# A change to a kernel

A Trainium2 kernel in Tile for eight cores. Each change is traced through the code before it is run; then its result is given, and at the end why.

## The inputs

From the reference program:

~~~python
kernel_name = 'mk_conv_preact_d2_conv_nhwc1024_r4_c8eeff'
~~~

The reference program's inputs, by name, type and shape, before any split over the cores:

~~~text
x: bfloat16 [32, 16, 16, 256]
L0_conv_Wq: bfloat16 [256, 256]
L0_conv_Wk: bfloat16 [256, 256]
L0_conv_Wv: bfloat16 [256, 256]
L0_conv_bv: bfloat16 [256]
L0_conv_Wo: bfloat16 [256, 256]
L0_conv_bo: bfloat16 [256]
L0_conv_logit_scale: bfloat16 [16, 1, 1]
L0_conv_cpb_w1: bfloat16 [128, 2]
L0_conv_cpb_b1: bfloat16 [128]
L0_conv_cpb_w2: bfloat16 [16, 128]
L1_conv_w_qkv0: bfloat16 [256, 768]
L1_conv_w_out0: bfloat16 [256, 256]
L1_conv_w_qkv1: bfloat16 [256, 768]
L1_conv_w_out1: bfloat16 [256, 256]
~~~

## The kernel

This version passes the check below.

~~~python
import math
from contextlib import ExitStack
import numpy as np
import ml_dtypes
from concourse.kernels.custom_comms.operand import get_peer_info
from concourse.libnrt import ArmIdentity
from concourse import mybir
import concourse.bass as bass
F32 = mybir.dt.float32
BF = mybir.dt.bfloat16
AF = mybir.ActivationFunctionType
ALU = mybir.AluOpType
NI = 4
SKEW = 3
P2P = (2, 3)
NODE = 128
PAS = {a.logical: a.pa for a in (ArmIdentity(i, n=NODE) for i in range(NODE))}
SAFE = 4.0
def input_shard_spec():
    return {"x": (("core_a", "core_b", "hbm"), None, None, None)}
def _consts():
    p = np.arange(128)
    cols = {}
    parts = []
    n = 0
    def add(name, a):
        nonlocal n
        full = np.zeros((128, a.shape[1]), np.float32)
        full[: a.shape[0]] = a
        cols[name] = (n, a.shape[1])
        n += a.shape[1]
        parts.append(full)
    q = np.arange(128)
    w, r, c = q // 64, (q // 8) % 8, q % 8
    src = r * 16 + (8 * w + c + 4) % 16
    P1 = np.zeros((128, 128))
    P1[src, q] = 1
    add("P1", P1)
    add("ident", np.eye(128))
    add("P2", P1.T)
    ss = np.zeros((128, 2, 32))
    for ch in range(2):
        for j in range(32):
            ss[:, ch, j] = (j % 16) == ch * 8 + p // 16
    add("ss", ss.reshape(128, 64))
    bd = ((p[:, None] % 32) // 16 == np.arange(32)[None, :] // 16) / 16.0
    add("bd", bd)
    vm = np.zeros((128, 2, 256))
    for s in range(2):
        vm[:, s, :] = (((p // 16) % 2) == s)[:, None]
    add("vm", vm.reshape(128, 512))
    m = np.zeros((16, 16), np.int32)
    cnt = 0
    for hs in ((0, -8), (-8, -4), (-4, None)):
        for ws in ((0, -8), (-8, -4), (-4, None)):
            m[hs[0] : hs[1], ws[0] : ws[1]] = cnt
            cnt += 1
    m = m.reshape(2, 8, 2, 8).transpose(0, 2, 1, 3).reshape(2, 2, 64)
    wm = np.zeros((2, 64, 2, 64))
    for t in range(2):
        for ww in range(2):
            wm[ww, :, t, :] = m[t, ww][:, None] == m[t, ww][None, :]
    add("wm", wm.reshape(128, 128))
    bi = np.zeros((64, 2, 2, 128))
    hc = p // 16
    for ch in range(2):
        for par in range(2):
            for j in range(32):
                bi[j, ch, par] = (hc + ch * 8 == j % 16) & (hc % 2 == par)
        for j in range(16):
            bi[32 + j, ch, 0] = hc + ch * 8 == j
    add("bi", bi.reshape(64, 512))
    add("one2", np.ones((2, 128)))
    qd = ((q // 8) % 8 // 4) * 2 + (q % 8) // 4
    ga = np.zeros((128, 128))
    for g in range(4):
        for ww in range(2):
            ga[32 * g + 8 * ww] = w == ww
            for k in range(4):
                ga[32 * g + 8 * ww + 1 + k] = (w == ww) & (qd == k)
    add("ga", ga)
    cb = np.concatenate(parts, 1).astype(ml_dtypes.bfloat16)
    grp = (p[:, None] // 8 == p[None, :] // 8).astype(np.float32)
    G = grp / 8.0
    v = np.arange(7, -8, -1, dtype=np.float32) / 7 * 8.0
    f = np.sign(v) * np.log2(np.abs(v) + 1.0) / 3.0
    f = np.broadcast_to(f, (128, 15))
    mk = np.zeros((128, 4))
    for k in range(2):
        mk[:, k] = (p // 16) % 2 == k
        mk[:, 2 + k] = (p // 32) % 2 == k
    cf = np.concatenate([G, mk], 1).astype(np.float32)
    f = np.array(f, np.float32)
    pen = np.zeros((128, 2, 4, 64))
    qd = qd[:64]
    for t in range(2):
        for ww in range(2):
            for k in range(4):
                ok = wm[ww, np.argmax(qd == k), t, :]
                for g in range(4):
                    pen[32 * g + 8 * ww + 1 + k, t] = (ok - 1) * 4096.0
    pen = pen.reshape(128, 512).astype(ml_dtypes.bfloat16)
    return cb, cols, cf, pen, f
def kernel(tc, ins, outs):
    nc = tc.nc
    out = outs[0]
    x = ins["x"]
    cb_np, cols, cf_np, pen_np, f_np = _consts()
    cb_d = nc.inline_tensor(cb_np, name="cb_tab")
    cf_d = nc.inline_tensor(cf_np, name="cf_tab")
    f_d = nc.inline_tensor(f_np, name="f_tab")
    pen_d = nc.inline_tensor(pen_np, name="pen_tab")
    with ExitStack() as es:
        const = es.enter_context(tc.sbuf_pool(name="const", bufs=1))
        big = es.enter_context(tc.sbuf_pool(name="big", bufs=1))
        wk = es.enter_context(tc.sbuf_pool(name="wk", bufs=1))
        sm = es.enter_context(tc.sbuf_pool(name="sm", bufs=8))
        ps = es.enter_context(tc.psum_pool(name="ps", bufs=4))
        pS = es.enter_context(tc.psum_pool(name="pS", bufs=1))
        x_sb = const.tile([128, NI, 2, 256], BF, name="x_sb")
        cb = const.tile([128, cb_np.shape[1]], BF, name="cb")
        cf = const.tile([128, cf_np.shape[1]], F32, name="cf")
        w4 = const.tile([128, 4, 2, 256], BF, name="w4")
        xf = x.rearrange("b h w c -> (h w) b c")
        def ld_x(eng, dst, b0, b1, part):
            if part == 0:
                eng.dma_start(out=dst[:, b0:b1, 0, :], in_=xf[64:192, b0:b1])
            elif part == 1:
                eng.dma_start(out=dst[0:64, b0:b1, 1, :], in_=xf[192:256, b0:b1])
            else:
                eng.dma_start(out=dst[64:128, b0:b1, 1, :], in_=xf[0:64, b0:b1])
        def ld_w(eng, dst, i):
            nm_ = ["Wq", "Wk", "Wv", "Wo"][i]
            eng.dma_start(out=dst[:, i, :, :], in_=ins["L0_conv_" + nm_].rearrange("(a p) i -> p a i", p=128))
        def ld_small(engs, small):
            ls, w1, b1, w2, f15 = small
            engs[0].dma_start(out=w1[:], in_=ins["L0_conv_cpb_w1"][:, :])
            engs[1].dma_start(out=b1[:], in_=ins["L0_conv_cpb_b1"].rearrange("(p o) -> p o", o=1))
            engs[0].dma_start(out=f15[:], in_=f_d[:, :])
            engs[2].dma_start(out=ls[0:16, :], in_=ins["L0_conv_logit_scale"].rearrange("h a b -> h (a b)"))
            engs[3].dma_start(out=w2[:], in_=ins["L0_conv_cpb_w2"][:, :])
        def small_tiles(pool, tag):
            return [
                pool.tile([p, n], dt, name=nm_, tag=nm_ if tag is None else f"{tag}{nm_}")
                for p, n, nm_, dt in (
                    (16, 1, "ls", BF),
                    (128, 2, "w1", BF),
                    (128, 1, "b1", BF),
                    (16, 128, "w2", BF),
                    (128, 15, "f15", F32),
                )
            ]
        tc.mark_branch_hint_location("row_maxima", "LikelyTaken", [mybir.EngineType.PE])
        small = small_tiles(const, None)
        lsr = const.tile([1, 16], BF, name="lsr")
        bv = const.tile([128, 2], BF, name="bv")
        bo = const.tile([1, 256], BF, name="bo")
        nc.sync.dma_start(out=lsr[:], in_=ins["L0_conv_logit_scale"].rearrange("h a b -> (a b) h"))
        nc.scalar.dma_start(out=cb[:, 0:256], in_=cb_d[:, 0:256])
        ld_x(nc.sync, x_sb, 0, 1, 0)
        ld_x(nc.scalar, x_sb, 0, 1, 1)
        ld_x(nc.sync, x_sb, 0, 1, 2)
        nc.scalar.preload_act_table_set("natural_log_exp_and_others")
        ld_small([nc.gpsimd, nc.gpsimd, nc.gpsimd, nc.gpsimd], small)
        nc.gpsimd.dma_start(out=cf[:], in_=cf_d[:, :])
        ld_w(nc.sync, w4, 0)
        ld_w(nc.scalar, w4, 1)
        for i in range(3):
            ld_x(nc.sync, x_sb, 1, 2, i)
        ld_w(nc.scalar, w4, 2)
        nc.sync.dma_start(out=cb[:, 256:], in_=cb_d[:, 256:])
        for i in range(3):
            ld_x(nc.sync, x_sb, 2, NI, i)
        ld_w(nc.sync, w4, 3)
        nc.gpsimd.dma_start(out=bv[:], in_=ins["L0_conv_bv"].rearrange("(c p) -> p c", p=128))
        nc.gpsimd.dma_start(out=bo[:], in_=ins["L0_conv_bo"].rearrange("(o c) -> o c", o=1))
        wqkv = const.tile([128, 2, 2, 768], BF, name="wqkv")
        wout = const.tile([128, 2, 2, 256], BF, name="wout")
        for i in range(2):
            nc.sync.dma_start(out=wqkv[:, i, :, :], in_=ins[f"L1_conv_w_qkv{i}"].rearrange("(k p) o -> p k o", p=128))
        for i in range(2):
            nc.sync.dma_start(out=wout[:, i, :, :], in_=ins[f"L1_conv_w_out{i}"].rearrange("(k p) o -> p k o", p=128))
        class K:
            pass
        def views(cb, cf, x, w4, small):
            def C(name):
                o, n = cols[name]
                return cb[:, o : o + n]
            K.ident, K.P1, K.P2, K.bd, K.one2, K.ga = C("ident"), C("P1"), C("P2"), C("bd"), C("one2"), C("ga")
            K.ssm = C("ss").rearrange("p (c j) -> p c j", c=2)
            K.vm = C("vm").rearrange("p (s c) -> p s c", s=2)
            K.wm = C("wm").rearrange("p (t n) -> p t n", t=2)
            K.bi = C("bi").rearrange("p (c a n) -> p c a n", c=2, a=2)
            K.G1, K.mq = cf[:, 0:128], cf[:, 130:132]
            K.x, K.w4 = x, w4
            K.ls, K.w1, K.b1, K.w2, K.f15 = small
        wz = const.tile([128, 512], BF, name="wz")
        nc.vector.memset(wz[:], 0.0)
        pw = ps.tile([128, 512], F32, name="pw", tag="mm")
        for i in range(5):
            nc.tensor.matmul(pw[:], wz[:, 0:128], wz[:], start=True, stop=True)
        epsb = const.tile([128, 1], F32, name="epsb")
        nc.vector.memset(epsb[:], 1e-5)
        c40 = const.tile([128, 1], F32, name="c40")
        nc.vector.memset(c40[:], 40.0)
        marks = {}
        m8 = const.tile([128, 1], F32, name="m8")
        nc.vector.memset(m8[:], -8.0)
        lsf = const.tile([64, 1], F32, name="lsf")
        nc.vector.memset(lsf[:], 8.0 * math.log(2.0))
        nm = const.tile([128, NI, 512], BF, name="nm")
        nc.vector.memset(nm[:], 0.0)
        lmax = const.tile([1, 1], F32, name="lmax")
        nc.vector.tensor_reduce(lmax[:], lsr[:], axis=mybir.AxisListType.X, op=ALU.max)
        flag = const.tile([1, 1], mybir.dt.int32, name="flag")
        nc.vector.tensor_scalar(flag[:], lmax[:], SAFE, None, op0=ALU.is_gt)
        wT = const.tile([128, 2, 4, 256], BF, name="wT")
        def weight_T(i):
            pt = ps.tile([128, 2, 256], BF, name="pt", tag="mm")
            for k in range(2):
                for a in range(2):
                    nc.tensor.transpose(pt[:, k, a * 128 : (a + 1) * 128], K.w4[:, i, a, k * 128 : (k + 1) * 128], K.ident)
            if i % 2:
                nc.scalar.copy(wT[:, :, i, :], pt[:])
            else:
                nc.vector.tensor_copy(wT[:, :, i, :], pt[:])
        E = const.tile([128, 4, 2, 4, 64], BF, name="E")
        th = const.tile([128, 16, 64], F32, name="th")
        def log_scale():
            nc.vector.tensor_scalar(
                lsf[0:16, :], K.ls[:], math.log(100.0), 8.0 * math.log(2.0), op0=ALU.min, op1=ALU.add
            )
        def setup_sigma(loop=False):
            w1f = const.tile([128, 3], F32, name="w1f", tag="w1f")
            nc.vector.tensor_copy(w1f[:, 0:2], K.w1[:])
            nc.vector.tensor_copy(w1f[:, 2:3], K.b1[:])
            pre = const.tile([128, 15, 15], F32, name="pre", tag="pre")
            pre2 = const.tile([128, 15, 15], F32, name="pre2", tag="pre2")
            nc.vector.tensor_scalar(
                pre[:], K.f15[:].unsqueeze(2).to_broadcast([128, 15, 15]), w1f[:, 0:1], w1f[:, 2:3], op0=ALU.mult, op1=ALU.add
            )
            nc.vector.scalar_tensor_tensor(
                pre2[:], K.f15[:].unsqueeze(1).to_broadcast([128, 15, 15]), w1f[:, 1:2], pre[:], op0=ALU.mult, op1=ALU.add
            )
            hT = const.tile([128, 8, 15, 8], BF, name="hT", tag="hT")
            for cn in range(8):
                if cn % 2:
                    nc.scalar.activation(hT[:, cn], pre2[:, :, 7 - cn : 15 - cn], AF.Relu)
                else:
                    nc.vector.tensor_scalar_max(hT[:, cn], pre2[:, :, 7 - cn : 15 - cn], 0.0)
            w2p = ps.tile([128, 16], BF, name="w2p", tag="mm")
            nc.tensor.transpose(w2p[:], K.w2[:], K.ident[0:16, 0:16])
            w2T = const.tile([128, 16], BF, name="w2T", tag="w2T")
            nc.vector.tensor_copy(w2T[:], w2p[:])
            yield
            thv = th[:].rearrange("p (g c a) n -> p c g a n", g=4, c=2)
            if loop:
                with tc.For_i(0, 8, 1) as rn:
                    hs = wk.tile([128, 8, 8, 8], BF, name="hs", tag="B1")
                    nc.vector.tensor_copy(hs[:], hT[:, :, bass.ds(7 - rn, 8), :])
                    pb = ps.tile([128, 8, 16], F32, name="pb", tag="mm")
                    for cn in range(8):
                        for w in range(2):
                            nc.tensor.matmul(
                                pb[w * 64 : w * 64 + 64, cn, :],
                                hs[:, cn].rearrange("p a b -> p (a b)"),
                                w2T[:],
                                start=True,
                                stop=True,
                            )
                    for c in range(2):
                        nc.vector.tensor_scalar(
                            thv[:, c, :, :, bass.ds(rn * 8, 8)],
                            pb[:].rearrange("p n (c g a) -> p c g a n", c=2, g=4)[:, c],
                            -40.0,
                            40.0,
                            op0=ALU.max,
                            op1=ALU.add,
                        )
            for half in range(0 if loop else 2):
                pb = ps.tile([128, 32, 16], F32, name="pb", tag="mm")
                for nn in range(32):
                    n = half * 32 + nn
                    rn, cn = n // 8, n % 8
                    lt = hT[:, cn, 7 - rn : 15 - rn, :].rearrange("p a b -> p (a b)")
                    for w in range(2):
                        marks["pb"] = nc.tensor.matmul(pb[w * 64 : w * 64 + 64, nn, :], lt, w2T[:], start=True, stop=True)
                for c in range(2):
                    nc.scalar.activation(
                        thv[:, c, :, :, half * 32 : half * 32 + 32],
                        pb[:].rearrange("p n (c g a) -> p c g a n", c=2, g=4)[:, c],
                        AF.Relu,
                        bias=c40[:],
                    )
            yield
            yield
            yield
            with ExitStack() as order:
                if not loop:
                    order.enter_context(tc.issue_after(marks["a"].ins))
                for hv in [slice(0, 16)] if loop else [slice(0, 8), slice(8, 16)]:
                    thf = th[:, hv].rearrange("p h n -> p (h n)")
                    nc.scalar.activation(thf, thf, AF.Exp, scale=-1.0, bias=c40[:])
                    nc.scalar.activation(thf, thf, AF.Ln, bias=1.0)
                    nc.scalar.activation(thf, thf, AF.Exp, scale=-1.0)
        def setup_E():
            yield from setup_sigma()
            e0 = const.tile([128, 4, 4, 64], BF, name="e0")
            for hv in (slice(0, 2), slice(2, 4)):
                nc.scalar.activation(
                    e0[:, hv].rearrange("p g c n -> p (g c n)"),
                    th[:, hv.start * 4 : hv.stop * 4].rearrange("p h n -> p (h n)"),
                    AF.Exp,
                    scale=16.0,
                    bias=m8[:],
                )
                for g in range(hv.start, hv.stop):
                    for t in range(2):
                        nc.gpsimd.tensor_tensor(
                            E[:, g, t], e0[:, g], K.wm[:, t].unsqueeze(1).to_broadcast([128, 4, 64]), op=ALU.mult
                        )
            yield
        xc = const.tile([128, NI, 2, 256], F32, name="xc")
        def setup_c():
            bvb = const.tile([128, 2, 128], BF, name="bvb")
            nc.gpsimd.tensor_copy(bvb[:], bv[:].unsqueeze(2).to_broadcast([128, 2, 128]))
            cp = ps.tile([128, 256], F32, name="cp", tag="mm")
            for k in range(2):
                nc.tensor.matmul(cp[:], bvb[:, k, :], wT[:, k, 3, :], start=(k == 0), stop=False)
            nc.tensor.matmul(cp[:], K.one2[0:1, :], bo[:], start=False, stop=True)
            cs = const.tile([128, 256], F32, name="cs")
            nc.scalar.copy(cs[:], cp[:])
            for i in range(NI):
                nc.gpsimd.tensor_add(xc[:, i], x_sb[:, i], cs[:].unsqueeze(1).to_broadcast([128, 2, 256]))
        vaug = [const.tile([128, 2, 16, 17], BF, name=f"vaug{i}") for i in range(NI)]
        every = big.tile([128, NI, 8, 512], BF, name="every")
        o_all = big.tile([128, NI, 2, 256], BF, name="o_all")
        def group_norm_T(src_tok, perm, b):
            pt = ps.tile([128, 2, 256], BF, name="pt2", tag="mm")
            for k in range(2):
                for t in range(2):
                    nc.tensor.transpose(
                        pt[:, k, t * 128 : (t + 1) * 128], src_tok[:, t, k * 128 : (k + 1) * 128], perm
                    )
            xT = wk.tile([128, 2, 256], BF, name="xT", tag=f"A{b}")
            nc.vector.tensor_copy(xT[:], pt[:])
            yield
            st = sm.tile([128, 2, 6], F32, name="st")
            ag = sm.tile([128, 2, 2], F32, name="ag")
            sv = sm.tile([128, 2, 1], F32, name="sv")
            for k in range(2):
                nc.vector.bn_stats(st[:, k], xT[:, k, :])
            for k in range(2):
                nc.vector.bn_aggr(ag[:, k], st[:, k])
            nc.vector.tensor_mul(sv[:], ag[:, :, 0:1], ag[:, :, 0:1])
            nc.vector.tensor_add(ag[:, :, 1:2], ag[:, :, 1:2], sv[:])
            gp = ps.tile([128, 2, 2], F32, name="gp", tag="mm")
            with ExitStack() as order:
                if "pb" in marks:
                    order.enter_context(tc.issue_after(marks.pop("pb").ins))
                nc.tensor.matmul(gp[:].rearrange("p a b -> p (a b)"), K.G1, ag[:].rearrange("p a b -> p (a b)"), start=True, stop=True)
            yield
            mm = sm.tile([128, 2], F32, name="mm_")
            m2 = sm.tile([128, 2], F32, name="m2")
            a = sm.tile([128, 2], F32, name="a")
            nc.scalar.copy(mm[:], gp[:, :, 0])
            nc.scalar.square(m2[:], gp[:, :, 0])
            nc.vector.tensor_sub(m2[:], gp[:, :, 1], m2[:])
            nc.scalar.activation(m2[:], m2[:], AF.Ln, bias=epsb[:])
            marks["a"] = nc.scalar.activation(a[:], m2[:], AF.Exp, scale=-0.5)
            xn = wk.tile([128, 2, 256], BF, name="xn", tag=f"B{b}")
            for k in range(2):
                nc.vector.tensor_scalar(
                    xn[:, k, :], xT[:, k, :], mm[:, k : k + 1], a[:, k : k + 1], op0=ALU.subtract, op1=ALU.mult
                )
            yield
            return xn
        def values(b, xn):
            va = vaug[b]
            pv = ps.tile([128, 2, 256], F32, name="pv", tag="mm")
            for t in range(2):
                for k in range(2):
                    nc.tensor.matmul(
                        pv[:, t, :], xn[:, k, t * 128 : (t + 1) * 128], wT[:, k, 2, :], start=(k == 0), stop=(k == 1)
                    )
            nc.scalar.copy(va[:, :, :, 0:16], pv[:].rearrange("p t (h e) -> p t h e", h=16))
        def front(b, with_v, xi):
            xn = yield from group_norm_T(xi, K.P1, b)
            qk = wk.tile([128, 2, 2, 256], BF, name="qk", tag=f"F{b}")
            for i in range(2):
                pq = ps.tile([128, 2, 256], F32, name="pq", tag="mm")
                for mch in range(2):
                    for k in range(2):
                        nc.tensor.matmul(
                            pq[:, mch, :], wT[:, k, i, mch * 128 : (mch + 1) * 128], xn[:, k, :], start=(k == 0), stop=(k == 1)
                        )
                nc.scalar.copy(qk[:, i], pq[:])
            sq = wk.tile([128, 2, 2, 256], BF, name="sq", tag=f"G{b}")
            for i in range(2):
                (nc.gpsimd if with_v and b else nc.vector).tensor_mul(sq[:, i], qk[:, i], qk[:, i])
            yield
            if with_v:
                values(b, xn)
                yield
            if b == 0 and with_v:
                log_scale()
            pss = ps.tile([64, 256], F32, name="pss", tag="mm")
            for i in range(2):
                for k in range(2):
                    nc.tensor.matmul(pss[i * 32 : i * 32 + 32, :], K.ssm[:, k, :], sq[:, i, k, :], start=(k == 0), stop=(k == 1))
            r = wk.tile([64, 256], BF, name="r", tag=f"R{b}")
            rl = wk.tile([64, 256], F32, name="rl", tag=f"D{b}")
            nc.vector.tensor_scalar_max(rl[:], pss[:], 1e-24)
            nc.scalar.activation(rl[:], rl[:], AF.Ln, scale=65536.0)
            nc.scalar.activation(r[:], rl[:], AF.Exp, scale=-0.5, bias=lsf[:])
            yield
            qh = wk.tile([128, 2, 2, 256], BF, name="qh", tag=f"G{b}")
            kh = wk.tile([128, 2, 256], BF, name="kh", tag=f"C{b}")
            prk = ps.tile([128, 2, 256], F32, name="prk", tag="mm")
            for c in range(2):
                nc.tensor.matmul(prk[:, c, :], K.bi[32:48, c, 0, :], r[32:48, :], start=True, stop=True, tile_position=(32, 0))
            nc.vector.tensor_mul(kh[:], qk[:, 1], prk[:])
            for c in range(2):
                prq = ps.tile([128, 2, 256], F32, name="prq", tag="mm")
                for a in range(2):
                    nc.tensor.matmul(prq[:, a, :], K.bi[0:16, c, a, :], r[0:16, :], start=True, stop=True, tile_position=(0, 0))
                nc.vector.tensor_mul(qh[:, c], qk[:, 0, c, :].unsqueeze(1).to_broadcast([128, 2, 256]), prq[:])
            yield
            S = [pS.tile([128, 2, 2, 2, 64], F32, name=f"S{g}") for g in range(4)]
            if with_v:
                for g in range(4):
                    nc.tensor.matmul(
                        S[g][:].rearrange("p t c a n -> p (t c a n)"),
                        K.ga[g * 32 : g * 32 + 32, :],
                        nm[g * 32 : g * 32 + 32, b, :],
                        start=True,
                        stop=False,
                        tile_position=(g * 32, 0),
                    )
            for c in range(2):
                for t in range(2):
                    for w in range(2):
                        o = t * 128 + w * 64
                        for g in range(4):
                            last = nc.tensor.matmul(
                                S[g][w * 64 : w * 64 + 64, t, c],
                                kh[g * 32 : g * 32 + 32, c, o : o + 64],
                                qh[g * 32 : g * 32 + 32, c, :, o : o + 64],
                                start=not with_v,
                                stop=not with_v or c + t == 2,
                                tile_position=(g * 32, w * 64),
                            )
            if with_v and b == 0:
                marks["S"] = last
            yield
            return S
        def layer0(b):
            S = yield from front(b, True, K.x[:, b])
            va = vaug[b]
            pe = wk.tile([128, 4, 512], BF, name="pe", tag=f"I{b}")
            P = wk.tile([128, 4, 2, 2, 2, 64], BF, name="P", tag=f"H{b}")
            for g in range(4):
                nc.scalar.activation(pe[:, g], S[g][:].rearrange("p t c a n -> p (t c a n)"), AF.Exp)
                nc.vector.tensor_mul(
                    P[:, g].rearrange("p t c a n -> p (t c a n)"), pe[:, g], E[:, g].rearrange("p t c n -> p (t c n)")
                )
            yield
            osb = wk.tile([128, 2, 256], BF, name="osb", tag=f"A{b}")
            for t in range(2):
                po = ps.tile([128, 16, 17], F32, name="po", tag="mm")
                for g in range(4):
                    for c in range(2):
                        for a in range(2):
                            h = c * 8 + g * 2 + a
                            for w in range(2):
                                sl = slice(w * 64, w * 64 + 64)
                                nc.tensor.matmul(
                                    po[sl, h, :],
                                    P[sl, g, t, c, a, :],
                                    va[sl, t, h, :],
                                    start=True,
                                    stop=True,
                                    tile_position=(w * 64, w * 64),
                                )
                rec = sm.tile([128, 16, 1], F32, name="rec")
                nc.vector.reciprocal(rec[:], po[:, :, 16:17])
                nc.vector.tensor_mul(
                    osb[:, t, :].rearrange("p (h e) -> p h e", h=16), po[:, :, 0:16], rec[:].to_broadcast([128, 16, 16])
                )
            yield
            pT = ps.tile([128, 2, 256], BF, name="pT", tag="mm")
            for t in range(2):
                for k in range(2):
                    nc.tensor.transpose(pT[:, k, t * 128 : (t + 1) * 128], osb[:, t, k * 128 : (k + 1) * 128], K.P2)
            oT = wk.tile([128, 2, 256], BF, name="oT", tag=f"B{b}")
            nc.vector.tensor_copy(oT[:], pT[:])
            yield
            pz = ps.tile([128, 2, 256], F32, name="pz", tag="mm")
            for t in range(2):
                for k in range(2):
                    nc.tensor.matmul(
                        pz[:, t, :], oT[:, k, t * 128 : (t + 1) * 128], wT[:, k, 3, :], start=(k == 0), stop=(k == 1)
                    )
            x1 = wk.tile([128, 2, 256], BF, name="x1", tag=f"J{b}")
            nc.vector.tensor_add(x1[:], pz[:], xc[:, b])
            yield
            return x1
        def layer1(b, x1):
            xr = yield from group_norm_T(x1, K.ident, b)
            xcl = wk.tile([128, 2, 256], BF, name="xcl", tag=f"C{b}")
            nc.gpsimd.tensor_copy(
                xcl[:].rearrange("p k (j i) -> p k j i", j=16), xr[:].rearrange("p k (i j) -> p k j i", j=16)
            )
            order = [(1, xr), (0, xcl)]
            qm = wk.tile([128, 2, 4, 256], BF, name="qm", tag=f"F{b}")
            kv = wk.tile([128, 2, 2, 512], BF, name="kv", tag=f"G{b}")
            km = wk.tile([128, 2, 2, 8, 2, 32], BF, name="km", tag=f"I{b}")
            for br, xn in order:
                for t in range(2):
                    pk = ps.tile([128, 512], F32, name="pk", tag="mm")
                    for k in range(2):
                        nc.tensor.matmul(
                            pk[:], xn[:, k, t * 128 : (t + 1) * 128], wqkv[:, br, k, 256:768], start=(k == 0), stop=(k == 1)
                        )
                    nc.scalar.copy(kv[:, br, t, :], pk[:])
                    nc.gpsimd.tensor_mul(
                        km[:, br, t],
                        kv[:, br, t, 0:256].rearrange("p (h e) -> p h e", h=8).unsqueeze(2).to_broadcast([128, 8, 2, 32]),
                        K.vm[:, :, 0:32].unsqueeze(1).to_broadcast([128, 8, 2, 32]),
                    )
                yield
                for hh in range(2):
                    pq = ps.tile([128, 2, 256], F32, name="pq1", tag="mm")
                    for hq in range(2):
                        for k in range(2):
                            nc.tensor.matmul(
                                pq[:, hq, :], wq2[:, br, k, hh * 2 + hq, :], xn[:, k, :], start=(k == 0), stop=(k == 1)
                            )
                    for s in range(2):
                        nc.scalar.activation(
                            qm[:, br, hh * 2 : hh * 2 + 2].rearrange("p h (i s j) -> p h i s j", s=2, j=16)[:, :, :, s, :],
                            pq[:].rearrange("p h (i s j) -> p h i s j", s=2, j=16)[:, :, :, s, :],
                            AF.Copy,
                            scale=K.mq[:, s : s + 1],
                        )
                yield
            M = [pS.tile([128, 2, 2, 4, 32], F32, name=f"M{g}", tag=f"S{g}") for g in range(4)]
            for br, xn in order:
                for t in range(2):
                    for hq in range(4):
                        for hp in range(2):
                            h = hq * 2 + hp
                            for g in range(4):
                                sl = slice(g * 32, g * 32 + 32)
                                nc.tensor.matmul(
                                    M[g][hp * 64 : hp * 64 + 64, br, t, hq],
                                    km[sl, br, t, h].rearrange("p s e -> p (s e)"),
                                    kv[sl, br, t, 256 + h * 32 : 288 + h * 32],
                                    start=True,
                                    stop=True,
                                    tile_position=(g * 32, hp * 64),
                                )
                yield
            Ms = wk.tile([128, 4, 2, 2, 4, 32], BF, name="Ms", tag=f"H{b}")
            for g in range(4):
                nc.vector.tensor_mul(
                    Ms[:, g].rearrange("p b t c e -> p (b t c) e"),
                    M[g][:].rearrange("p b t c e -> p (b t c) e"),
                    K.bd.unsqueeze(1).to_broadcast([128, 16, 32]),
                )
            yield
            oTs = [None, None]
            for br, xn in order:
                pO = ps.tile([128, 2, 256], F32, name="pO", tag="mm")
                for g in range(4):
                    for t in range(2):
                        o = t * 128 + g * 32
                        for hq in range(4):
                            for hp in range(2):
                                cg = (hq % 2) * 2 + hp
                                sl = slice(hp * 64, hp * 64 + 64)
                                nc.tensor.matmul(
                                    pO[cg * 32 : cg * 32 + 32, hq // 2, o : o + 32],
                                    Ms[sl, g, br, t, hq, :],
                                    qm[sl, br, hq, o : o + 32],
                                    start=True,
                                    stop=True,
                                    tile_position=(hp * 64, cg * 32),
                                )
                oT = wk.tile([128, 2, 256], BF, name=f"oT1_{br}", tag=f"{'DA'[br]}{b}")
                if br == 0:
                    nc.scalar.copy(
                        oT[:].rearrange("p k (i j) -> p k i j", j=16), pO[:].rearrange("p k (j i) -> p k i j", j=16)
                    )
                else:
                    nc.scalar.copy(oT[:], pO[:])
                oTs[br] = oT
                yield
            py = ps.tile([128, 2, 256], F32, name="py", tag="mm")
            for t in range(2):
                for j, (br, k) in enumerate([(1, 0), (1, 1), (0, 0), (0, 1)]):
                    nc.tensor.matmul(
                        py[:, t, :], oTs[br][:, k, t * 128 : (t + 1) * 128], wout[:, br, k, :], start=(j == 0), stop=(j == 3)
                    )
                if b == NI - 1:
                    nc.vector.tensor_add(o_all[:, b, t], py[:, t], x1[:, t])
            if b < NI - 1:
                nc.vector.tensor_add(o_all[:, b], py[:], x1[:])
        def run(gen):
            while True:
                try:
                    next(gen)
                except StopIteration as e:
                    return e.value
        def row_maxima():
            cb_g = wk.tile([128, cb_np.shape[1]], BF, name="cb_g", tag="G2")
            cf_g = wk.tile([128, cf_np.shape[1]], F32, name="cf_g", tag="A2")
            x_g = wk.tile([128, NI, 2, 256], BF, name="x_g", tag="H2")
            w4_g = wk.tile([128, 2, 2, 256], BF, name="w4_g", tag="I2")
            sm_g = small_tiles(wk, "g")
            nc.sync.dma_start(out=cb_g[:], in_=cb_d[:, :])
            nc.sync.dma_start(out=cf_g[:], in_=cf_d[:, :])
            for i in range(3):
                ld_x(nc.sync, x_g, 0, NI, i)
            for i in range(2):
                ld_w(nc.sync, w4_g, i)
            ld_small([nc.sync] * 4, sm_g)
            views(cb_g, cf_g, x_g, w4_g, sm_g)
            for i in range(2):
                weight_T(i)
            run(setup_sigma(True))
            log_scale()
            pen = wk.tile([128, 512], BF, name="pen", tag="D1")
            nc.sync.dma_start(out=pen[:], in_=pen_d[:, :])
            LB = [wk.tile([128, 4, 4, 64], F32, name=f"LB{t}", tag=f"{'GH'[t]}1") for t in range(2)]
            wmb = wk.tile([128, 2, 64], F32, name="wmb", tag="J1")
            nc.vector.tensor_scalar(wmb[:], K.wm, 30000.0, -30008.0, op0=ALU.mult, op1=ALU.add)
            for t in range(2):
                for g in range(4):
                    nc.vector.scalar_tensor_tensor(
                        LB[t][:, g],
                        th[:, g * 4 : g * 4 + 4, :],
                        16.0,
                        wmb[:, t].unsqueeze(1).to_broadcast([128, 4, 64]),
                        op0=ALU.mult,
                        op1=ALU.add,
                    )
            mxz = wk.tile([128, 4, 128], BF, name="mxz", tag="F1")
            nc.vector.memset(mxz[:], 0.0)
            with tc.For_i(0, NI, 1) as b:
                xi = wk.tile([128, 2, 256], BF, name="xi", tag="J2")
                nc.vector.tensor_copy(xi[:].unsqueeze(1), x_g[:, bass.ds(b, 1)])
                S = run(front(0, False, xi))
                for g in range(4):
                    tb = wk.tile([128, 2, 4, 64], BF, name="tb", tag="A1")
                    for t in range(2):
                        nc.vector.tensor_add(tb[:, t], S[g][:, t].rearrange("p c a n -> p (c a) n"), LB[t][:, g])
                    pm = ps.tile([128, 4, 128], BF, name="pm", tag="mm")
                    for tc_ in range(4):
                        nc.tensor.transpose(
                            pm[:, tc_, :],
                            tb[:].rearrange("p t (c a) n -> p (t c) (a n)", c=2)[:, tc_, :],
                            K.ident,
                        )
                    for w in range(2):
                        nc.vector.tensor_reduce(
                            mxz[:, :, 32 * g + 8 * w : 32 * g + 8 * w + 1],
                            pm[:, :, w * 64 : w * 64 + 64],
                            axis=mybir.AxisListType.X,
                            op=ALU.max,
                        )
                pn = ps.tile([128, 4, 128], F32, name="pn", tag="mm")
                for tc_ in range(4):
                    nc.tensor.matmul(pn[:, tc_, :], mxz[:, tc_, :], K.ident, start=True, stop=True)
                nc.vector.tensor_sub(
                    nm[:, bass.ds(b, 1), :], pen[:].unsqueeze(1), pn[:].rearrange("p a n -> p (a n)").unsqueeze(1)
                )
        ov = out.rearrange("(r b) h w c -> b (h w) r c", b=NI)
        def image(b):
            x1 = yield from layer0(b)
            yield from layer1(b, x1)
            stores = [[(slice(64, 192), slice(0, 128))], [(slice(192, 256), slice(0, 64)), (slice(0, 64), slice(64, 128))]]
            ev = every[:, b].rearrange("p r (t c) -> p t r c", t=2)
            parts = [slice(0, 256), slice(256, 512)] if b == NI - 1 else [slice(0, 512)]
            sems = cc.sems[b : b + len(parts)]
            oc = o_all[:, b].rearrange("p t c -> p (t c)")
            if b in P2P:
                for arm in tc.SwitchCoreId([mybir.EngineType.Pool], n=NODE):
                    rank = arm.logical % 8
                    home = get_peer_info(arm.pa, PAS[arm.logical - rank])
                    for part, sem in zip(parts, sems):
                        cc.remote_dma(
                            every[:, b, rank, part],
                            oc[:, part],
                            remote_sem=sem,
                            pid=home.peer_pid,
                            routing_id=home.peer_routing_id,
                            dma_engine_mask=home.peer_dma_mask,
                        )
                    if rank == 0:
                        senders = [PAS[arm.logical + r] for r in range(8)]
                        inc = sum(bin(get_peer_info(pa, arm.pa).peer_dma_mask).count("1") for pa in senders)
                        for part, sem in zip(parts, sems):
                            cc.wait_inc(sem, inc, acquire=[every[:, b, :, part]])
            else:
                inc = cc.remote_dma_broadcast_einops(every[:, b], oc, remote_sem=sems[0], repeat="R p f -> S p R f")
                cc.wait_inc(sems[0], inc, acquire=[every[:, b]])
            for t in range(2):
                for rows, p in stores[t]:
                    nc.sync.dma_start(out=ov[b, rows], in_=ev[p, t])
            yield
        wq2 = const.tile([128, 2, 2, 4, 128], BF, name="wq2")
        def setup_q():
            for i in range(2):
                for k in range(2):
                    nc.gpsimd.tensor_copy(
                        wq2[:, i, k].rearrange("p c (h s e) -> p (c h) s e", h=2, s=2),
                        wqkv[:, i, k, 0:256].rearrange("p (h e) -> p h e", h=8).unsqueeze(2).to_broadcast([128, 8, 2, 32]),
                    )
        def setup():
            e = setup_E()
            next(e)
            weight_T(0)
            weight_T(1)
            weight_T(2)
            yield
            yield from e
            setup_q()
        def late_setup():
            with tc.issue_after(marks["S"].ins):
                weight_T(3)
                setup_c()
            yield
        big_scale = nc.values_load(flag[0:1, 0:1], min_val=0, max_val=1)
        with tc.If(big_scale > 0, preferred_fallthrough_block=True, label="row_maxima"):
            row_maxima()
        tc.no_sync_barrier()
        views(cb, cf, x_sb, w4, small)
        for i in range(2):
            pw = ps.tile([128, 512], F32, name="pw", tag="mm")
            nc.tensor.matmul(pw[:], wz[:, 0:128], wz[:], start=True, stop=True)
        for v in vaug:
            nc.gpsimd.memset(v[:], 1.0)
        for b in P2P:
            nc.gpsimd.memset(every[:, b], 0.0)
        with tc.collective(replica_groups=[list(range(8))], shared_outs=[every[:]], sems=NI + 1) as cc:
            first = setup()
            next(first)
            gens = [(0, image(0)), (0, first), (8, late_setup())] + [(b * SKEW, image(b)) for b in range(1, NI)]
            tick = 0
            while gens:
                for st, g in list(gens):
                    if tick >= st:
                        try:
                            next(g)
                        except StopIteration:
                            gens.remove((st, g))
                tick += 1
~~~

## The check

Each version is built for the chip and then run in the instruction-level simulator with its race detector on. The run must end, and the outputs must be finite and agree with the reference within bounds. A version can fail by a data race, a semaphore race, a deadlock, NaN or inf, wrong values, a read of memory that it has not written, or a refusal by the build. The simulator fills memory that was never written with NaN and refuses most reads of bytes that still belong to an earlier tile. Tile gives a tile its slot at its first write; tiles of one tag take their slots in the order in which the code first writes them, while other ready work may be reordered; a deadlock over slots is found when the kernel is built. The race detector takes semaphore waits and drains, with what follows from them, as order. Queue order serves between TensorE's matmuls and transposes, except in the row-tile case below; on another engine it does not order a compute instruction's write after an earlier compute instruction's read, whatever the distance. It also counts as data races, when nothing orders them, two engines on one PSUM bank and 32-partition quadrant, reads included; two matmuls from different row tiles of one tiling mode into one bank and quadrant; and two Pool instructions in which different Q7 cores both read or both write the same 16 partitions, the cores being counted from each operand's start partition. A wait on an engine's compute instruction covers its earlier compute instructions. Most reads of SBUF or PSUM bytes last written under another tensor's name are refused, padding included.

## Change 1, to the kernel above

~~~diff
--- before.py
+++ after.py
@@ -11,7 +11,7 @@
 AF = mybir.ActivationFunctionType
 ALU = mybir.AluOpType
 NI = 4
-SKEW = 3
+START = (0, 3, 7, 10)
 P2P = (2, 3)
 NODE = 128
 PAS = {a.logical: a.pa for a in (ArmIdentity(i, n=NODE) for i in range(NODE))}
@@ -741,12 +741,10 @@
             nc.tensor.matmul(pw[:], wz[:, 0:128], wz[:], start=True, stop=True)
         for v in vaug:
             nc.gpsimd.memset(v[:], 1.0)
-        for b in P2P:
-            nc.gpsimd.memset(every[:, b], 0.0)
         with tc.collective(replica_groups=[list(range(8))], shared_outs=[every[:]], sems=NI + 1) as cc:
             first = setup()
             next(first)
-            gens = [(0, image(0)), (0, first), (8, late_setup())] + [(b * SKEW, image(b)) for b in range(1, NI)]
+            gens = [(0, image(0)), (0, first), (8, late_setup())] + [(START[b], image(b)) for b in range(1, NI)]
             tick = 0
             while gens:
                 for st, g in list(gens):
~~~

### Trace

1. The hunks in order.
 - `SKEW = 3` becomes `START = (0, 3, 7, 10)`, a constant.
 - `for b in P2P: nc.gpsimd.memset(every[:, b], 0.0)` goes. It covered `every[:, 2]` and `every[:, 3]`, each [128, 8, 512] bf16, in pool `big`, one buffer.
 - `gens` takes `START[b]` for b = 1..3. `gens` takes

2. Is any name left dangling? `SKEW` was used only in the replaced `gens` line. `START` has four entries and the comprehension runs `range(1, NI)`, so the indices are 1, 2, 3. Closed.

3. Do the new starts make S and M collide on the one-buffer tags? Counting `next` calls of one image from 0: xT at 0, `gp` at 1, `xn` at 2, qk at 3, values at 4, `r` at 5, `qh` at 6, S written at 7 and read by `AF.Exp` at 8. Then `po` 9, `oT` 10, `x1` 11, second norm 12 to 14, kv/qm 15 to 18, M written at 19 and 20, read by `Ms` at 21, `pO` 22 and 23, `py` and stores 24.
 - S writes fall at ticks 7, 10, 14, 17; reads at 8, 11, 15, 18.
 - M intervals are 19-21, 22-24, 26-28, 29-31.
 The last S read (18) precedes the first M (19), and no intervals overlap. Before the change they were 7, 10, 13, 16 and 19-21, 22-24, 25-27, 28-30. The slot order S0, S1, S2, S3, M0, M1, M2, M3 is unchanged, so no new slot cycle comes from these tags.

4. Do the `marks` still exist when read? `marks["a"]` is set by image 0 at tick 2 and read by `setup_sigma` at tick 3, where image 0 and `first` both precede image 1 in the list. `marks["S"]` is set at tick 7 (`if with_v and b == 0`) and `late_setup` starts at 8. `marks["pb"]` is set at tick 0 and popped at tick 1. None involves images 2 or 3. `xc` is traced at tick 8 and first read at tick 11. Closed.

5. Per-image wk tags (`A2`, `G3` and so on) are separate for each b; shifting a whole image keeps their internal order. Most `mm` tiles are evacuated in the tick that writes them; `gp` lives over one tick boundary, with four buffers. No printed line holds four across ticks. Semaphores `cc.sems[b : b + len(parts)]` give [2] for image 2 and [3], [4] for image 3, within `NI + 1` = 5. Closed.

6. Who now writes `every[:, 2]` and `every[:, 3]` before they are read? For b = 0 and 1, `remote_dma_broadcast_einops` fills `every[:, b]` on all eight cores, and every core waits. For b in `P2P`, each core sends only to `home`, computed from `PAS[arm.logical - rank]`: the rank 0 core of its group. The destination is `every[:, b, rank, part]` on that core.
 - Rank 0 gets eight slices r = 0..7 and waits under `if rank == 0`, so its bytes are complete.
 - Rank 5 sends and receives nothing for images 2 and 3; no line writes its own `every[:, 2]`.

7. Does rank 5 read those bytes? The stores follow outside the `SwitchCoreId` loop and have no rank test: `nc.sync.dma_start(out=ov[b, rows], in_=ev[p, t])`, with `ev = every[:, b]...`. They run on all cores, for b = 2 and 3 too. Earlier the bytes were zero from the memset; now ranks 1 to 7 read the simulator's NaN fill and write it to `out`. No other writer covers them: `shared_outs=[every[:]]` only names the tensor in the printed lines; whether entering the collective fills it is not printed.

8. Might that be harmless because only rank 0 carries the result? The earlier version stored zeros for images 2 and 3 on ranks 1 to 7, so those values apparently were not compared with the reference. Finite zeros are not NaN, however: the check also demands finite outputs, and a store carrying the NaN fill meets that demand on seven cores. The memset's role is exactly to make these copies finite.

9. Did the memset serve as an order too? On rank 0 it preceded remote writes; without it there is one access fewer to order. The Pool neighbours are the `vaug` memsets, on other tensors. No race arises from the removal.

10. Weighing: the start shift closes. The removed memset leaves bytes on seven cores that no printed line writes and that unconditional stores read, on every schedule. The cause is a never-written read; with a NaN fill it should show as NaN in the stores to `out`. A report as an uninitialised read is the near alternative; a pass would need the non-zero ranks to be ignored wholly.

Verdict before the run: it produces NaN or inf (chance of passing: 13 in 100).

### Result

The version read memory that it had not written, or went out of bounds.

~~~text
concourse.bass_interp.WorkerFailure: Worker process crashed during simulation: 2 (exit code 1), 3 (exit code 1), 4 (exit code 1), 6 (exit code 1)
Worker 2 raised RuntimeError: Attempt to read data for sbuf tensor every_186 (id: 36) accessed memory that's uninitialized
(The other workers' errors are in this exception's `raised`, and on stderr.)
~~~

## Trying a fix

Steps 6 and 7 found it: `every_186` is the tile `every`, and workers 2, 3, 4 and 6 are non-zero ranks, whose stores read bytes that no line writes. The deleted memset set it off. A local fill of images 2 and 3 before the collective is needed.

~~~diff
--- before.py
+++ after.py
@@ -742,4 +742,6 @@
         for v in vaug:
             nc.gpsimd.memset(v[:], 1.0)
+        for b in P2P:
+            nc.gpsimd.memset(every[:, b], 0.0)
         with tc.collective(replica_groups=[list(range(8))], shared_outs=[every[:]], sems=NI + 1) as cc:
             first = setup()
~~~

Every core fills `every[:, 2]` and `every[:, 3]` before the collective, where the passing version did, so the unconditional stores read zeros or received slices. The starts in `START` stay. The failing version was built, so slots closed; the remaining risk is a race or slot deadlock that the early crash hid, or that the fill's extra Pool work brings with the new tracing order. Steps 3 to 5 make that unlikely. Chance of passing: 95 in 100.

The patched version passed the check.

The run confirms that the fill restored before the collective makes the stores of images 2 and 3 readable on every core, and that the starts in `START` pass with it; the patched version was not run on a chip. The patch cures the fault. It gives up the change's second part, the removal of the memsets. The same fill would also serve earlier, once `every` exists. Rank 0 needs none, since all eight of its slices arrive. The fill is not the only way, though the try calls it needed: a broadcast like that of images 0 and 1 would write the same bytes on every core. The early crash could hide a race, but no slot deadlock, since that is found when the kernel is built.

## Why change 1 failed

The rule comes from the check and the message: a store's read of SBUF bytes never written is refused, whether or not the values that the read would carry are compared with the reference. Before the change, the Pool memsets under `for b in P2P` had written these bytes on every core. They made the bytes defined as zeros, not results.

On a chip (not run) nothing would refuse the read: seven cores would store stale bytes where the passing kernels store zeros, and rank 0's eight received slices would be untouched. Mainly the checker objects, though stale bytes might not be finite.

The trace in hindsight. The cause forecast was right, but not the way it shows: NaN in the stores was forecast, and the run stopped at the read of uninitialised memory. Steps 6 and 7 decided it.

Step 6 is false in "Rank 5 sends and receives nothing": every arm runs `cc.remote_dma`, so rank 5 sends its slice to `home` and only receives nothing. Step 7 is false in "read the simulator's NaN fill and write it to `out`", step 8 in "a store carrying the NaN fill meets that demand", and step 10 in "it should show as NaN": the read was refused, so no store carried the fill, and NaN would break the demand for finite outputs, not meet it.

Step 7's doubt about whether entering the collective fills `every` is settled: it does not. Step 8's view that ranks 1 to 7 are not compared for images 2 and 3 rests on inference; the passing zeros of the first kernel and of the patched version support it. The tick counts of step 3 recount correctly.

To carry over. When a change drops a fill of a receive buffer, check for each core whether the remaining writes reach every byte that the core still reads, above all where a send goes only to one home core.
